# Moving more of the last group's convolution heads into the trailing phase, and the wait that guards reuse of the pair-product buffer

A Trainium2 kernel in raw Bass, reviewed for correctness before it was run.

## The reference

~~~python
import numpy as np
import jax
import jax.numpy as jnp
def _softmax(x, axis=-1):
    return jax.nn.softmax(x, axis=axis)
def _gelu(x):
    return jax.nn.gelu(x, approximate=True)
def _silu(x):
    return jax.nn.silu(x)
def _sigmoid(x):
    return jax.nn.sigmoid(x)
def _layernorm(x, axis=-1, eps=1e-05):
    m = jnp.mean(x, axis=axis, keepdims=True)
    v = jnp.var(x, axis=axis, keepdims=True)
    return (x - m) / jnp.sqrt(v + eps)
def _scatter_add(tgt, idx, src, axis=0):
    return tgt.at[idx].add(src)
def _segment_sum(src, seg, n):
    return jax.ops.segment_sum(src, seg, n)
kernel_name = 'mk_decoder_preln_d1_seqx_r8_b837f6'
def setup_inputs(seed: int=0):
    np.random.seed(seed)
    _w = jnp.asarray
    def _rec_inputs():
        import jax
        import jax.numpy as jnp
        _rk = jax.random.key(seed)
        x = 0.0003765 + 1 * jax.random.normal(jax.random.fold_in(_rk, 1), (16, 128, 256), jnp.float32)
        _lenS = 128 - jax.random.randint(jax.random.fold_in(_rk, 7), (16,), 0, max(1, 128 // 4) + 1, jnp.int32)
        _lenS2 = 128 - jax.random.randint(jax.random.fold_in(_rk, 8), (16,), 0, max(1, 128 // 4) + 1, jnp.int32)
        _ctx_2048P = jax.random.normal(jax.random.fold_in(_rk, 11), (16, 16, 256), jnp.float32)
        _ctx_2048c = jax.random.dirichlet(jax.random.fold_in(_rk, 511), 0.3 * jnp.ones((16,), jnp.float32), (16, 128))
        _ctx_2048t = jnp.einsum('bsk,bkd->bsd', _ctx_2048c, _ctx_2048P)
        _ctx_2048t = _ctx_2048t * jax.lax.rsqrt(jnp.mean(jnp.square(_ctx_2048t)) + 1e-12) * 0.953939
        ctx_2048 = -0.000292821 + 1.00034 * (_ctx_2048t + 0.3 * jax.random.normal(jax.random.fold_in(_rk, 611), (16, 128, 256), jnp.float32))
        return (x, ctx_2048)
    x, ctx_2048 = _rec_inputs()
    def _L0_attn_setup():
        import jax, jax.numpy as jnp
        import numpy as np
        B, S, H_DIM = (2, 256, 256)
        N_HEADS, D_HEAD = (16, 128)
        key = jax.random.key(seed)
        k1, k2, k3 = jax.random.split(key, 3)
        x = jax.random.normal(k1, (B, S, H_DIM), dtype=jnp.float32)
        w_qkv = jax.random.normal(k2, (H_DIM, 3 * N_HEADS * D_HEAD), dtype=jnp.float32) * 0.02
        w_o = jax.random.normal(k3, (N_HEADS * D_HEAD, H_DIM), dtype=jnp.float32) * 0.02
        return {'x': x, 'w_qkv': w_qkv, 'w_o': w_o}
    _L0_attn_all = _L0_attn_setup()
    _L0_attn_in = {k: v for k, v in _L0_attn_all.items() if k in ('w_qkv', 'w_o')}
    del _L0_attn_all
    def _L0_xattn_setup():
        import jax, jax.numpy as jnp
        import numpy as np
        key = jax.random.key(seed)
        k1, k2, k3, k4, k5 = jax.random.split(key, 5)
        B, D_MODEL, L = (2, 128, 256)
        HEAD_DIM = 8
        H = D_MODEL // HEAD_DIM
        return {'k': jax.random.normal(k1, (B, D_MODEL, L), dtype=jnp.float32), 'v': jax.random.normal(k2, (B, D_MODEL, L), dtype=jnp.float32), 'q': jax.random.normal(k3, (B, D_MODEL, L), dtype=jnp.float32), 'ssm_kernel': jax.random.normal(k4, (H, L), dtype=jnp.float32), 'D': jax.random.normal(k5, (H,), dtype=jnp.float32), 'head_dim': HEAD_DIM}
    _L0_xattn_all = _L0_xattn_setup()
    _L0_xattn_in = {k: v for k, v in _L0_xattn_all.items() if k in ('ssm_kernel', 'D')}
    del _L0_xattn_all
    def _L0_ffn_setup():
        import jax, jax.numpy as jnp
        import numpy as np
        def binarize_weight(w):
            alpha = jnp.mean(jnp.abs(w), axis=tuple(range(1, w.ndim)), keepdims=True)
            bw = jnp.where(w >= 0, 1.0, -1.0) * alpha
            return jax.lax.stop_gradient(bw - w) + w
        key = jax.random.key(seed)
        k1, k2, k3 = jax.random.split(key, 3)
        in_features, out_features = (256, 256)
        x = jax.random.normal(k1, (8, 256, in_features), dtype=jnp.float32)
        std = np.sqrt(2.0 / out_features).astype(np.float32)
        weight = jax.random.normal(k2, (out_features, in_features), dtype=jnp.float32) * std
        bias = jax.random.normal(k3, (out_features,), dtype=jnp.float32) * 0.01
        return {'x': x, 'weight': weight, 'bias': bias}
    _L0_ffn_all = _L0_ffn_setup()
    _L0_ffn_in = {k: v for k, v in _L0_ffn_all.items() if k in ('weight', 'bias')}
    del _L0_ffn_all
    return {'x': x, 'ctx_2048': ctx_2048, 'L0_attn_w_qkv': _L0_attn_in['w_qkv'], 'L0_attn_w_o': _L0_attn_in['w_o'], 'L0_xattn_ssm_kernel': _L0_xattn_in['ssm_kernel'], 'L0_xattn_D': _L0_xattn_in['D'], 'L0_ffn_weight': _L0_ffn_in['weight'], 'L0_ffn_bias': _L0_ffn_in['bias']}
def reference(x, ctx_2048, L0_attn_w_qkv, L0_attn_w_o, L0_xattn_ssm_kernel, L0_xattn_D, L0_ffn_weight, L0_ffn_bias):
    import jax
    import jax.numpy as jnp
    def _L0_attn_ref(x, w_qkv, w_o):
        import jax, jax.numpy as jnp
        import numpy as np
        B, S, H_DIM = (2, 256, 256)
        N_HEADS, D_HEAD = (16, 128)
        b, s, _ = x.shape
        qkv = jnp.einsum('bsh,hf->bsf', x, w_qkv)
        qkv = qkv.reshape(b, s, 3, N_HEADS, D_HEAD)
        q, k, v = (qkv[:, :, 0], qkv[:, :, 1], qkv[:, :, 2])
        q = q.transpose(0, 2, 1, 3)
        k = k.transpose(0, 2, 1, 3)
        v = v.transpose(0, 2, 1, 3)
        scores = jnp.einsum('bhqd,bhkd->bhqk', q, k) / jnp.sqrt(jnp.float32(D_HEAD))
        probs = jax.nn.softmax(scores, axis=-1)
        values = jnp.einsum('bhqk,bhkd->bhkd', probs, v)
        values = values.transpose(0, 2, 1, 3).reshape(b, s, N_HEADS * D_HEAD)
        out = jnp.einsum('bsf,fh->bsh', values, w_o)
        return out
    def _L0_xattn_ref(k, v, q, ssm_kernel, D, head_dim):
        import jax, jax.numpy as jnp
        import numpy as np
        B, HD, L = k.shape
        H = HD // head_dim
        fft_size = 2 * L
        k_ = k.reshape(B, H, head_dim, L)
        v_ = v.reshape(B, H, head_dim, L)
        q_ = q.reshape(B, H, head_dim, L)
        kv = jnp.einsum('bhil,bhjl->bijhl', k_, v_)
        kv_f = jnp.fft.rfft(kv, n=fft_size)
        kernel_f = jnp.fft.rfft(ssm_kernel, n=fft_size)
        y = jnp.fft.irfft(kv_f * kernel_f, n=fft_size)[..., :L]
        out = y + kv * D[None, None, None, :, None]
        out = jnp.einsum('bijhl,bhil->bjhl', out, q_)
        out = jnp.transpose(out, (0, 2, 1, 3)).reshape(B, H * head_dim, L)
        return out.astype(k.dtype)
    def _L0_ffn_ref(x, weight, bias):
        import jax, jax.numpy as jnp
        import numpy as np
        def binarize_weight(w):
            alpha = jnp.mean(jnp.abs(w), axis=tuple(range(1, w.ndim)), keepdims=True)
            bw = jnp.where(w >= 0, 1.0, -1.0) * alpha
            return jax.lax.stop_gradient(bw - w) + w
        bw = binarize_weight(weight)
        return jnp.einsum('bsi,oi->bso', x, bw) + bias
    x = x + _L0_attn_ref(_layernorm(x, axis=-1), L0_attn_w_qkv, L0_attn_w_o)
    x = x + _L0_xattn_ref(ctx_2048, ctx_2048, _layernorm(x, axis=-1), L0_xattn_ssm_kernel, L0_xattn_D, 8)
    x = x + _L0_ffn_ref(_layernorm(x, axis=-1), L0_ffn_weight, L0_ffn_bias)
    return x
_drawn_inputs = setup_inputs
def setup_inputs(seed=0):
    import zlib
    import numpy as np
    out = dict(_drawn_inputs(seed))
    spreads = {}
    factors = {'L0_ffn_bias': 200.0}
    for name, (base, spread) in spreads.items():
        noise = np.random.default_rng([zlib.crc32(name.encode()), seed]).standard_normal(out[name].shape)
        drawn = base * np.exp(spread * noise) if base else spread * noise
        out[name] = jnp.asarray(drawn.astype(out[name].dtype))
    for name, factor in factors.items():
        out[name] = (out[name] * factor).astype(out[name].dtype)
    return out
~~~

## The kernel before

This version passed the check below.

Parts that the change does not touch are left out, as marked.

~~~python
import concourse.bass as bass
from concourse import mybir
from contextlib import ExitStack
F32 = mybir.dt.float32
FR = mybir.dt.float32r
ALU = mybir.AluOpType
ACT = mybir.ActivationFunctionType
AX = mybir.AxisListType
def decoder_layer(nc, x, ctx_in, w_qkv, w_o, ssm, skip, w_lin, bias, out):
    P = 128
    NSEQ, SEQ, DM = x.shape
    HD = P
    HEADS = w_o.shape[0] // HD
    PAIRS = HEADS // 2
    KC = DM // P
    NB = 4
    GROUPS = NSEQ // NB
    LAST = GROUPS - 1
    TOK = NB * SEQ
    SCALE = float(HD) ** -0.5
    EPS = 1e-5
    CH = ssm.shape[0]
    CI = P // CH
    TRI = CI * (CI + 1) // 2
    OFF = [i * CI - i * (i - 1) // 2 for i in range(CI)]
    QH = CH // 4
    VBUF = 4
    OWN = {(7, 0): ("ctx", 0), (7, 1): ("ctx", 1)}
    for h, at in enumerate([(10, 2), (11, 1), (11, 2), (11, 3), (12, 0), (12, 1), (12, 2), (12, 3), (13, 2), (13, 3),
                            (14, 2), (14, 3), (15, 0), (15, 1), (15, 2), (15, 3)]):
        OWN[at] = ("conv", h)
    FORMER = {(5, 0): ("ln2", 0), (5, 2): ("ln2", 1), (10, 3): ("back", 0),
              (11, 0): ("back", 1), (13, 0): ("ln3", 0), (13, 1): ("ln3", 1), (14, 0): ("lin", 0), (14, 1): ("lin", 1)}
    LATE = dict(zip([(0, 1), (0, 2), (0, 3), (1, 1), (1, 3), (2, 1), (2, 3), (3, 0)], [("conv", h) for h in range(8, CH)]))
    USES = {"first": {**OWN, (6, 2): ("lin_w", 0)}, "middle": {**OWN, **FORMER},
            "last": {at: use for at, use in {**OWN, **FORMER}.items() if use not in LATE.values()},
            "after": {**LATE, (5, 0): ("ln2", 0), (5, 1): ("ln2", 1), (10, 0): ("back", 0), (10, 1): ("back", 1),
                      (11, 0): ("ln3", 0), (11, 1): ("lin", 0), (12, 0): ("ln3", 1), (12, 1): ("lin", 1)}}
    MIX_EARLY = {5: [("gate", 0, 0), ("gate", 0, 1)], 6: [("mix", 0, 0)], 7: [("mix", 0, 1)], 8: [("gate", 2, 2)],
                 9: [("mix", 2, 1)], 10: [("mix", 3, 1)]}
    MIX_LATE = {5: [("gate", 0, 2)], 6: [("mix", 1, 0), ("mix", 1, 1)], 7: [("gate", 2, 0), ("gate", 2, 1)],
                8: [("mix", 2, 0)], 9: [("mix", 3, 0)]}
    GATE_POOL = {6: [(1, 0), (1, 1)], 7: [(1, 2)], 8: [(3, 0)], 9: [(3, 1), (3, 2)]}
    def bank_turn(kind, g, use):
        first, middle = len(USES["first"]), len(USES["middle"])
        before = 0 if kind == "first" else (g - 1) * middle + first
        if kind == "after":
            before -= middle - len(USES["last"])
        order = [USES[kind][at] for at in sorted(USES[kind])]
        return before + order.index(use) + 1
    def runs(kind, h):
        return {"first": h >= 0, "middle": True, "last": True, "after": h < 0}[kind]
    ctx = ExitStack()
    with ctx:
        def sb(name, shape, dt=F32):
            return ctx.enter_context(nc.sbuf_tensor(name, [P] + shape, dt))
        def bank(name):
            return ctx.enter_context(nc.psum_tensor(name, [P, 512], F32))
        def sem(name):
            return ctx.enter_context(nc.semaphore(name))
        ident = sb("ident", [P])
        zero = sb("zero", [1])
        one = sb("one", [1])
        zero_r = sb("zero_r", [1], FR)
        one_r = sb("one_r", [1], FR)
        minus_half = sb("minus_half", [NB])
        toeplitz = sb("toeplitz", [CH, 2 * P])
        wv_hi = sb("wv_hi", [KC, HEADS * HD], FR)
        wv_lo = sb("wv_lo", [KC, HEADS * HD], FR)
        wo_hi = sb("wo_hi", [HEADS, DM], FR)
        wo_lo = sb("wo_lo", [HEADS, DM], FR)
        lin_hi = sb("lin_hi", [KC, DM], FR)
        lin_lo = sb("lin_lo", [KC, DM], FR)
        bias_sb = sb("bias_sb", [DM])
        w_raw = sb("w_raw", [2, 2, KC, HD])
        w_hi = sb("w_hi", [2, 2, KC, HD], FR)
        w_lo = sb("w_lo", [2, 2, KC, HD], FR)
        inputs = sb("inputs", [2, NB, DM])
        x_in, ctx_sb = inputs[:, 0], inputs[:, 1]
        xT_hi = sb("xT_hi", [KC, TOK], FR)
        xT_lo = sb("xT_lo", [KC, TOK], FR)
        qk = sb("qk", [2, 2, TOK])
        probs = sb("probs", [NB, SEQ])
        neg_max = sb("neg_max", [2, NB])
        row_sum = sb("row_sum", [2, NB])
        row_inv = sb("row_inv", [2, NB])
        probs_hi = sb("probs_hi", [2, NB, SEQ], FR)
        probs_lo = sb("probs_lo", [2, NB, SEQ], FR)
        v_sb = sb("v_sb", [VBUF, TOK])
        vals_hi = sb("vals_hi", [TOK], FR)
        vals_lo = sb("vals_lo", [TOK], FR)
        ctx_T = sb("ctx_T", [KC, CH, NB, CI])
        kv_mem = sb("kv_mem", [2 * KC * QH * NB * TRI])
        kv = kv_mem[:, :].rearrange("p (r c h b t) -> p r c h b t", r=2, c=KC, h=QH, b=NB)
        conv = sb("conv", [KC, CH, NB, TRI])
        def as_gated(flat):
            return flat.rearrange("p (n j i) -> p n j i", j=CI, i=CI)
        gated0 = as_gated(kv_mem[:, 0:KC * CH * CI * CI])
        gated1 = sb("gated1", [KC * CH, CI, CI])
        gated2 = as_gated(inputs[:, :, :, :].rearrange("p r b n -> p (r b n)"))
        GATED = {"middle": [gated0, gated1, gated0, gated1], "last": [gated0, gated1, gated0, gated1],
                 "after": [gated0, gated1, gated0, gated2]}
        x2 = sb("x2", [NB, DM])
        ln = sb("ln", [NB, DM])
        ln2_T = sb("ln2_T", [KC, CH, NB, CI])
        ln3_hi = sb("ln3_hi", [KC, TOK], FR)
        ln3_lo = sb("ln3_lo", [KC, TOK], FR)
        y = sb("y", [NB, DM])
        stats = sb("stats", [3, NB, 6])
        mv = sb("mv", [3, NB, 2])
        veps = sb("veps", [3, NB])
        rstd = sb("rstd", [3, NB])
        pace = sb("pace", [4])
        flat0 = gated1[:, :, :, :].rearrange("p n j i -> p (n j i)")
        flat1 = kv_mem
        WB = KC * 2 * HD
        wv_sb = flat0[:, 0:2 * WB].rearrange("p (r c n) -> p r c n", r=2, c=KC)
        wo_sb = flat0[:, 2 * WB:4 * WB].rearrange("p (r h n) -> p r h n", r=2, h=2)
        lin_sb = flat1[:, 0:WB].rearrange("p (o n) -> p o n", o=KC)
        lin_bin = flat1[:, WB:2 * WB].rearrange("p (o n) -> p o n", o=KC)
        alpha = sb("alpha", [KC])
        pad_sb = flat1[:, 2 * WB:2 * WB + 3 * P]
        skip_sb = sb("skip_sb", [1])
        pad_dram = nc.dram_tensor("padded_kernel", [CH, 3 * P], F32, kind="Internal")
        rows_dram = nc.dram_tensor("toeplitz_rows", [P, CH, 2 * P], F32, kind="Internal")
        bank_qk = [bank("bank_q"), bank("bank_k")]
        bank_s, bank_v, bank_c = bank("bank_s"), bank("bank_v"), bank("bank_c")
        bank_o = [bank("bank_o0"), bank("bank_o1")]
        bank_x = bank("bank_x")
        x_loaded = [sem("x_loaded0"), sem("x_loaded1")]
        x2_loaded, ctx_loaded = sem("x2_loaded"), sem("ctx_loaded")
        w_loaded = [sem("w_loaded0"), sem("w_loaded1")]
        prep_loaded = [sem("prep_loaded0"), sem("prep_loaded1")]
        lin_loaded, ssm_loaded = sem("lin_loaded"), sem("ssm_loaded")
        pad_stored, rows_stored, toeplitz_loaded = sem("pad_stored"), sem("rows_stored"), sem("toeplitz_loaded")
        y_free = sem("y_free")
        ln_stats = [sem(f"ln_stats{k}") for k in range(3)]
        ln_mv = [sem(f"ln_mv{k}") for k in range(3)]
        ln_var = [sem(f"ln_var{k}") for k in range(3)]
        ln_rstd = [sem(f"ln_rstd{k}") for k in range(3)]
        ln_ready = [sem(f"ln_ready{k}") for k in range(3)]
        xT_done, xT_hi_ready, xT_ready = sem("xT_done"), sem("xT_hi_ready"), sem("xT_ready")
        w_hi_ready, w_ready = sem("w_hi_ready"), sem("w_ready")
        qk_done = [sem("q_done"), sem("k_done")]
# ... lines 145 to 150 left out
        att_done, x2_summed = sem("att_done"), sem("x2_summed")
        x_written, x_read = sem("x_written"), sem("x_read")
        x_hi_ready = sem("x_hi_ready")
        kv_ready = sem("kv_ready")
# ... lines 155 to 161 left out
                eng.wait_ge(signal, count)
        def gate_part(eng, kind, b, part):
            pc = conv[:, :, :, b].rearrange("p c h t -> p (c h) t")
            qc = ln2_T[:, :, :, b].rearrange("p c h i -> p (c h) i")
            o = GATED[kind][b]
            if part < 2:
                for i in (range(3), range(3, CI))[part]:
                    last = eng.tensor_tensor(o[:, :, i:CI, i], pc[:, :, OFF[i]:OFF[i] + CI - i],
                                             qc[:, :, i:i + 1].to_broadcast([P, KC * CH, CI - i]), ALU.mult)
            else:
                for j in range(CI - 1):
                    last = eng.tensor_tensor(o[:, :, j, j + 1:CI], pc[:, :, OFF[j] + 1:OFF[j] + CI - j],
                                             qc[:, :, j + 1:CI], ALU.mult)
            return last
        x_dram = x.rearrange("(g b) s d -> g s b d", b=NB)
        ctx_dram = ctx_in.rearrange("(g b) s d -> g s b d", b=NB)
        out_dram = out.rearrange("(g b) s d -> g s b d", b=NB)
        w_dram = w_qkv.rearrange("(c p) (m n) -> m p c n", p=P, m=3)
        wo_dram = w_o.rearrange("(h d) n -> d h n", d=HD)
        lin_dram = w_lin.rearrange("(o p) n -> p o n", p=P)
        block = ctx.enter_context(nc.Block())
        @block.sync
        def _(sp):
            def load_head(g, h):
                after(sp, w_ready, g * HEADS + h - 1)
                for m in range(2):
                    sp.dma_start(w_raw[:, h % 2, m], w_dram[m, :, :, h * HD:(h + 1) * HD]).then_inc(w_loaded[h % 2], 16)
            def load_x(g):
                for s in range(2):
                    sp.dma_start(x_in[:, 2 * s:2 * s + 2], x_dram[g, :, 2 * s:2 * s + 2]).then_inc(x_loaded[s], 16)
            def load_prep(p):
                after(sp, prep_ready, 2 * (p - 1))
                sp.dma_start(wv_sb[:, p % 2], w_dram[2, :, :, 2 * p * HD:(2 * p + 2) * HD]).then_inc(prep_loaded[p % 2], 16)
                sp.dma_start(wo_sb[:, p % 2], wo_dram[:, 2 * p:2 * p + 2, :]).then_inc(prep_loaded[p % 2], 16)
            def store_y(kind, g):
                p = g - 1
                for s in range(2):
                    sp.wait_ge(x_read, bank_turn(kind, g, ("lin", s)))
                    sp.dma_start(out_dram[p, :, 2 * s:2 * s + 2], y[:, 2 * s:2 * s + 2]).then_inc(y_free, 16)
            def toeplitz_part(n):
                if n == 0:
                    sp.wait_ge(pad_ready, 1)
                    sp.dma_start(pad_dram[:, :], pad_sb[0:CH, :]).then_inc(pad_stored, 16)
                elif n == 1:
                    sp.wait_ge(pad_stored, 16)
                    sp.dma_start(rows_dram[:, :, :].rearrange("l h m -> h l m"),
                                 bass.AP(pad_dram, P, [[3 * P, CH], [-1, P], [1, 2 * P]])).then_inc(rows_stored, 16)
                else:
                    sp.wait_ge(rows_stored, 16)
                    sp.dma_start(toeplitz[:, :, :], rows_dram[:, :, :]).then_inc(toeplitz_loaded, 16)
            def group(kind, g, last):
                for h in range(2, HEADS):
                    load_head(g, h)
                    if kind == "first" and h % 2 == 1 and h // 2 + 1 < PAIRS:
                        load_prep(h // 2 + 1)
                    if kind == "first" and h in (4, 6, 8):
                        toeplitz_part(h // 2 - 2)
                    if h == 5 and not last:
                        sp.wait_ge(xT_ready, 2 * g + 2)
                        load_x(g + 1)
                    if h == 10 and not last:
                        sp.wait_ge(x_written, bank_turn(kind, g, ("ctx", 1)))
                        sp.dma_start(ctx_sb[:, :, :], ctx_dram[g + 1]).then_inc(ctx_loaded, 16)
                if not last:
                    load_head(g + 1, 0)
                    load_head(g + 1, 1)
                if kind != "first":
                    sp.wait_ge(y_biased, 2 * g)
                    sp.wait_ge(ln_ready[2], 2 * g)
                    sp.dma_start(x2[:, :, :], x_dram[g]).then_inc(x2_loaded, 16)
                    store_y(kind, g)
            load_x(0)
            load_head(0, 0)
            load_head(0, 1)
            load_prep(0)
            load_prep(1)
            sp.dma_start(ctx_sb[:, :, :], ctx_dram[0]).then_inc(ctx_loaded, 16)
            sp.dma_start(pad_sb[0:CH, P:3 * P], ssm).then_inc(ssm_loaded, 16)
            sp.dma_start(skip_sb[0:CH, :], skip.rearrange("(h a) -> h a", a=1)).then_inc(ssm_loaded, 16)
            sp.dma_start(lin_sb, lin_dram).then_inc(lin_loaded, 16)
            sp.dma_start(bias_sb[:, :], bias.rearrange("(a n) -> a n", a=1).partition_broadcast(P)).then_inc(y_free, 16)
            sp.dma_start(x2[:, :, :], x_dram[0]).then_inc(x2_loaded, 16)
            group("first", 0, False)
            with sp.Fori(1, LAST) as g:
                group("middle", g, False)
            group("last", LAST, True)
            store_y("after", GROUPS)
            sp.wait_ge(y_free, 32 * GROUPS + 16)
        @block.gpsimd
        def _(pool):
            def split_head(g, h):
                r = h % 2
                after(pool, qk_done[1], g * HEADS + h - 1)
                pool.wait_ge(w_loaded[r], g * 16 * HEADS + 32 * (h // 2 + 1))
                raw = w_raw[:, r].rearrange("p m c n -> p (m c n)")
                hi = w_hi[:, r].rearrange("p m c n -> p (m c n)")
                lo = w_lo[:, r].rearrange("p m c n -> p (m c n)")
                nc.gpsimd.tensor_tensor(hi, raw, zero[:, :].to_broadcast([P, 2 * KC * HD]), ALU.add).then_inc(w_hi_ready, 1)
                pool.wait_ge(w_hi_ready, g * HEADS + h + 1)
                nc.gpsimd.tensor_tensor(lo, raw, hi.bitcast(F32), ALU.subtract).then_inc(w_ready, 1)
            def power(k, n, s):
                pool.wait_ge(ln_var[k], 2 * n + s + 1)
                nc.gpsimd.tensor_tensor(rstd[:, k, 2 * s:2 * s + 2], veps[:, k, 2 * s:2 * s + 2],
                                        minus_half[:, 0:2], ALU.pow).then_inc(ln_rstd[k], 1)
            def products(kind, g, q):
                if q < 2:
                    pool.wait_ge(x_read, bank_turn(kind, g, ("ctx", 1)))
                    if q == 0 and kind != "first":
                        pool.wait_ge(mix_ready, 8 * (g - 1) + 6)
                else:
                    pool.wait_ge(x_written, bank_turn(kind, g, ("conv", QH * (q - 1) - 1)))
                for i in range(CI):
                    k_i = ctx_T[:, :, q * QH:(q + 1) * QH, :, i:i + 1].rearrange("p c h b i -> p c (h b) i")
                    k_j = ctx_T[:, :, q * QH:(q + 1) * QH, :, i:CI].rearrange("p c h b i -> p c (h b) i")
                    o = kv[:, q % 2, :, :, :, OFF[i]:OFF[i] + CI - i].rearrange("p c h b t -> p c (h b) t")
                    last = nc.gpsimd.tensor_tensor(o, k_i.to_broadcast([P, KC, QH * NB, CI - i]), k_j, ALU.mult)
                last.then_inc(kv_ready, 1)
            def gate(kind, g, b, part):
                if part == 0:
                    pool.wait_ge(x_read, bank_turn(kind, g, ("ln2", b // 2)))
                    if b == 3 and kind != "after":
                        pool.wait_ge(mix_ready, 8 * (g - 1) + 3)
                last = gate_part(nc.gpsimd, kind, b, part)
                if part == 2:
                    last.then_inc(gated_ready[1], 1)
            def add_bias(kind, g, s):
                if s == 0:
                    pool.wait_ge(y_free, 32 * (g - 1) + 16)
                pool.wait_ge(x_read, bank_turn(kind, g, ("back", s)))
                nc.gpsimd.tensor_tensor(y[:, 2 * s:2 * s + 2], x2[:, 2 * s:2 * s + 2],
                                        bias_sb[:, :].rearrange("p (b n) -> p b n", b=1).to_broadcast([P, 2, DM]),
                                        ALU.add).then_inc(y_biased, 1)
            nc.gpsimd.memset(zero[:, :], 0.0)
            nc.gpsimd.memset(one[:, :], 1.0)
            nc.gpsimd.memset(minus_half[:, :], -0.5).then_inc(consts_ready, 1)
            nc.gpsimd.memset(pad_sb[0:CH, 0:P], 0.0).then_inc(pad_zeroed, 1)
            nc.gpsimd.memset(ident[:, :], 0.0).then_inc(consts_ready, 1)
            pool.wait_ge(consts_ready, 2)
            nc.gpsimd.tensor_tensor(zero_r[:, :], zero[:, :], zero[:, :], ALU.add).then_inc(consts_ready, 1)
            nc.gpsimd.tensor_tensor(one_r[:, :], one[:, :], zero[:, :], ALU.add).then_inc(consts_ready, 1)
            nc.gpsimd.affine_select(out=ident[:, :], in_=ident[:, :], compare_op=ALU.not_equal, fill=1.0,
                                    base=0, pattern=[[-1, P]], channel_multiplier=1).then_inc(consts_ready, 1)
            def group(kind, g, last):
                for t in range(2, HEADS + 2):
                    if kind != "first" and t == 5:
                        power(1, g - 1, 0)
                        power(1, g - 1, 1)
                    if t < HEADS and kind != "after":
                        split_head(g, t)
                    if t >= HEADS and not last:
                        split_head(g + 1, t - HEADS)
                    if kind != "first":
                        for q, part in GATE_POOL.get(t, ()):
                            gate(kind, g, q, part)
                        if t == 12:
                            for s in range(2):
                                power(2, g - 1, s)
                                if kind == "after":
                                    add_bias(kind, g, s)
                            if kind != "after":
                                add_bias(kind, g, 0)
                                add_bias(kind, g, 1)
                    if kind != "after":
                        if t in (10, 11, 13, 14):
                            products(kind, g, (10, 11, 13, 14).index(t))
                    if t == 14 and not last:
                        power(0, g + 1, 0)
                        power(0, g + 1, 1)
            power(0, 0, 0)
            power(0, 0, 1)
            split_head(0, 0)
            split_head(0, 1)
            group("first", 0, False)
            with pool.Fori(1, LAST) as g:
                group("middle", g, False)
            group("last", LAST, True)
            group("after", GROUPS, True)
        @block.scalar
        def _(act):
            def xT_high(g):
                for c in range(KC):
                    act.wait_ge(xT_done, 2 * g + c + 1)
                    after(act, v_done, g * HEADS)
                    nc.scalar.activation(xT_hi[:, c], bank_qk[c][:, :], ACT.Copy).then_inc(xT_hi_ready, 1)
            def save_qk(g, h, m):
                act.wait_ge(qk_done[m], g * HEADS + h + 1)
                after(act, scores_done, g * HEADS + h - 1)
                nc.scalar.activation(qk[:, m, h % 2], bank_qk[m][:, :], ACT.Copy,
                                     scale=(SCALE, 1.0)[m]).then_inc(qk_ready[m], 1)
            def exps(g, h):
                act.wait_ge(max_ready, g * HEADS + h + 1)
                after(act, probs_lo_ready, g * HEADS + h)
                for b in range(NB):
                    last = nc.scalar.activation(probs[:, b], bank_s[:, b * SEQ:(b + 1) * SEQ], ACT.Exp,
                                                bias=neg_max[:, h % 2, b:b + 1], accum_out=row_sum[:, h % 2, b:b + 1])
                last.then_inc(probs_ready, 1)
            def probs_high(g, h):
                act.wait_ge(divided, g * HEADS + h + 1)
                after(act, col_done, g * HEADS + h - 1)
                nc.scalar.activation(probs_hi[:, h % 2], probs[:, :, :], ACT.Copy).then_inc(probs_hi_ready, 1)
            def save_v(g, h):
                act.wait_ge(v_done, g * HEADS + h + 1)
                after(act, vals_lo_ready, g * HEADS + h - VBUF + 1)
                nc.scalar.activation(v_sb[:, h % VBUF], bank_v[:, :], ACT.Copy).then_inc(v_saved, 1)
            def vals_high(g, h):
                act.wait_ge(vals_ready, g * HEADS + h + 1)
                after(act, att_done, g * HEADS + h)
                nc.scalar.activation(vals_hi[:, :], v_sb[:, h % VBUF], ACT.Copy).then_inc(vals_hi_ready, 1)
            def prep_high(p):
                act.wait_ge(prep_loaded[p % 2], 32 * (p // 2 + 1))
                nc.scalar.activation(wv_hi[:, :, 2 * p * HD:(2 * p + 2) * HD], wv_sb[:, p % 2],
                                     ACT.Copy).then_inc(prep_hi_ready, 1)
                nc.scalar.activation(wo_hi[:, 2 * p:2 * p + 2], wo_sb[:, p % 2], ACT.Copy).then_inc(prep_hi_ready, 1)
            def read_bank(kind, g, at):
                what, n = USES[kind].get(at, ("", 0))
                b_h_i = bank_x[:, :].rearrange("p (b h i) -> p b h i", b=NB, h=CH)
                if what == "ctx":
                    after(act, kv_ready, 4 * g)
                    o, i = ctx_T[:, n].rearrange("p h b i -> p b h i"), b_h_i
                elif what == "conv":
                    if n == 0 and kind != "first":
                        for ready in gated_ready:
                            act.wait_ge(ready, 2 * g)
                    o = conv[:, :, n].rearrange("p c b t -> p c (b t)")
                    i = bank_x[:, 0:KC * NB * TRI].rearrange("p (c n) -> p c n", c=KC)
                elif what == "lin_w":
                    o, i = lin_hi[:, :, :].rearrange("p c n -> p (c n)"), bank_x[:, :]
                elif what == "ln2":
                    half = ln2_T[:, :, :, 2 * n:2 * n + 2].rearrange("p c h b i -> p c b h i")
                    half_bank = bank_x[:, :].rearrange("p (c b h i) -> p c b h i", c=KC, b=2, h=CH)
                    act.wait_ge(x_written, bank_turn(kind, g, (what, n)))
                    nc.scalar.activation(half[:, 0], half_bank[:, 0], ACT.Copy)
                    o, i = half[:, 1], half_bank[:, 1]
                elif what == "ln3":
                    o, i = ln3_hi[:, :, 2 * n * P:(2 * n + 2) * P], bank_x[:, :].rearrange("p (c t) -> p c t", c=KC)
                else:
                    return
                if what != "ln2":
                    act.wait_ge(x_written, bank_turn(kind, g, (what, n)))
                if what in ("lin_w", "ln3"):
                    nc.scalar.activation(o, i, ACT.Copy).then_inc(x_hi_ready, 1)
                else:
                    nc.scalar.activation(o, i, ACT.Copy).then_inc(x_read, 1)
            def group(kind, g, last):
                for t in range(HEADS):
# ... lines 407 to 415 left out
                    if runs(kind, t - 1):
                        exps(g, t - 1)
                    if t == HEADS - 1 and not last:
                        xT_high(g + 1)
                    if runs(kind, t - 2):
                        vals_high(g, t - 2)
                    if kind != "after":
                        save_v(g, t)
                    if kind == "first" and t % 2 == 0 and t // 2 + 2 < PAIRS:
                        prep_high(t // 2 + 2)
                    read_bank(kind, g, (t, 3))
# ... lines 427 to 435 left out
        def _(dve):
# ... lines 437 to 486 left out
            def gate(kind, g, b, part):
                if part == 0:
                    dve.wait_ge(x_read, bank_turn(kind, g, ("ln2", b // 2)))
                    if b == 2:
                        dve.wait_ge(mix_ready, 8 * (g - 1) + (2 if kind == "after" else 4))
                last = gate_part(nc.vector, kind, b, part)
                if part == 2:
                    last.then_inc(gated_ready[0], 1)
            def mix(kind, g, b, c):
                dve.wait_ge(gated_ready[b % 2], 2 * (g - 1) + b // 2 + 1)
                nc.vector.tensor_reduce(out=ln[:, b, c * P:(c + 1) * P].rearrange("p (h j) -> p h j", h=CH),
                                        in_=GATED[kind][b][:, c * CH:(c + 1) * CH], op=ALU.add,
                                        axis=AX.X).then_inc(mix_ready, 1)
            def mixing_piece(kind, g, piece):
                what, b, part = piece
                (gate if what == "gate" else mix)(kind, g, b, part)
            def sum_x2(p, s):
                if s == 0:
# ... lines 505 to 511 left out
            def x3_moments(kind, g, s):
                dve.wait_ge(x_read, bank_turn(kind, g, ("back", s)))
                ln_moments(2, g - 1, x2, s)
            def read_bank(kind, g, at):
# ... lines 516 to 528 left out
                if what == "lin":
                    dve.wait_ge(y_biased, 2 * (g - 1) + s + 1)
                dve.wait_ge(x_written, bank_turn(kind, g, (what, s)))
                t = (y if what == "lin" else x2)[:, 2 * s:2 * s + 2].rearrange("p b n -> p (b n)")
                nc.vector.tensor_tensor(t, bank_x[:, :], t, ALU.add).then_inc(x_read, 1)
            def prep_low(p):
# ... lines 535 to 559 left out
            def group(kind, g, last):
                for t in range(HEADS):
# ... lines 562 to 567 left out
                    if runs(kind, t - 2):
                        probs_low(g, t - 2)
                    if kind != "first" and t == 3:
                        x2_moments(g - 1, 1)
                    if kind != "first" and t == 4:
                        ln_normalise(1, g - 1, x2, 0)
                        ln_normalise(1, g - 1, x2, 1)
                    for piece in MIX_EARLY.get(t, ()) if kind != "first" else ():
                        mixing_piece(kind, g, piece)
                    read_bank(kind, g, (t, 1))
                    if not last and t in (13, 14):
                        ln1_moments(g + 1, t - 13)
                    read_bank(kind, g, (t, 2))
                    if runs(kind, t - 1):
                        row_max(g, t - 1)
                    if t == HEADS - 1 and not last:
                        xT_low(g + 1)
                    if runs(kind, t - 2):
                        weigh(g, t - 2)
                    if kind != "first" and t == 2:
                        sum_x2(g - 1, 0)
                        sum_x2(g - 1, 1)
                        x2_moments(g - 1, 0)
                    if kind != "first" and t == 11:
                        x3_moments(kind, g, 0)
                    if kind != "first" and t == 12:
                        ln_normalise(2, g - 1, x2, 0)
                        ln_normalise(2, g - 1, x2, 1)
                    read_bank(kind, g, (t, 3))
                    if kind == "first":
                        if t % 2 == 1 and t // 2 + 2 < PAIRS:
                            prep_low(t // 2 + 2)
                        if t in (2, 4):
                            binarise(t // 2 - 1)
                    else:
                        for piece in MIX_LATE.get(t, ()):
                            mixing_piece(kind, g, piece)
                        if t == 11:
                            x3_moments(kind, g, 1)
                    if not last:
                        if t == 14:
                            if kind != "first":
                                dve.wait_ge(x_written, bank_turn(kind, g, ("ln3", 1)))
                            ln_normalise(0, g + 1, x_in, 0)
                            ln_normalise(0, g + 1, x_in, 1)
# ... lines 613 to 647 left out
            dve.wait_ge(pad_zeroed, 1)
            nc.vector.tensor_tensor(pad_sb[0:CH, P:P + 1], pad_sb[0:CH, P:P + 1], skip_sb[0:CH, :],
                                    ALU.add).then_inc(pad_ready, 1)
            group("first", 0, False)
# ... lines 652 to 656 left out
        def _(pe):
# ... lines 658 to 671 left out
            def project_qk(g, h, m):
# ... lines 673 to 675 left out
                for c in range(KC):
                    if h == 0 and m == 0:
                        pe.wait_ge(xT_ready, 2 * g + c + 1)
                    last = three(bank_qk[m][:, :], w_hi[:, h % 2, m, c], w_lo[:, h % 2, m, c],
# ... lines 680 to 707 left out
            def output_product(kind, g, h):
# ... lines 709 to 718 left out
                for b in range(NB):
                    s = slice(b * P, (b + 1) * P)
                    last = three(bank_o[b // 2][:, (b % 2) * DM:(b % 2 + 1) * DM], vals_hi[:, s], vals_lo[:, s],
                                 wo_hi[:, h], wo_lo[:, h], False, h == HEADS - 1 and b % 2 == 1)
                last.then_inc(att_done, 1)
            def transpose_next_x(g):
# ... lines 725 to 749 left out
            def convolve(g, h):
                if h % QH == 0:
                    pe.wait_ge(kv_ready, 4 * g + h // QH + 1)
                src = kv[:, (h // QH) % 2, :, h % QH].rearrange("p c b t -> p c (b t)")
                n = NB * TRI
                near, far = toeplitz[:, h, 0:P], toeplitz[:, h, P:2 * P]
# ... lines 756 to 772 left out
            def write_bank(kind, g, at):
                if at not in USES[kind]:
                    return
                what, n = USES[kind][at]
                after(pe, x_read, bank_turn(kind, g, (what, n)) - 1)
                if what == "ln2":
                    pe.wait_ge(ln_ready[1], 2 * (g - 1) + n + 1)
# ... lines 780 to 783 left out
                elif what == "back":
                    if kind == "after":
                        last = back_and_sum(g, n)
                    else:
                        pe.wait_ge(mix_ready, 8 * g)
                        last = back_to_tokens(range(2 * n, 2 * n + 2))
# ... lines 790 to 792 left out
                elif what == "lin":
                    last = linear(n)
                elif what == "conv":
                    if kind == "first" and n == 0:
                        pe.wait_ge(toeplitz_loaded, 16)
                    last = convolve(g - 1 if kind == "after" else g, n)
                else:
                    last = transpose_lin()
                last.then_inc(x_written, 1)
            def group(kind, g, last):
                for t in range(HEADS):
# ... lines 804 to 806 left out
                    if kind != "after":
                        project_qk(g, t, 1)
                    if runs(kind, t - 1) and kind == "after":
                        scores(g, t - 1)
                    write_bank(kind, g, (t, 1))
                    changing = t == HEADS - 1 and not last
                    if runs(kind, t - 3) and not changing:
                        output_product(kind, g, t - 3)
                    if not changing:
                        write_bank(kind, g, (t, 2))
                    if runs(kind, t - 1) and kind != "after":
                        scores(g, t - 1)
                    if changing:
                        transpose_next_x(g + 1)
                        write_bank(kind, g, (t, 2))
                    if runs(kind, t - 2) and not changing:
                        column_sums(g, t - 2)
                    if kind != "after":
# ... lines 825 to 836 left out
_INS = ["x", "ctx_2048", "L0_attn_w_qkv", "L0_attn_w_o", "L0_xattn_ssm_kernel", "L0_xattn_D", "L0_ffn_weight",
        "L0_ffn_bias"]
def kernel(**inputs):
# ... lines 840 to 845 left out
    for name in _INS:
        a = _np.ascontiguousarray(inputs[name])
        arrays[f"in_{name}"] = a
        args.append(nc.dram_tensor(f"in_{name}", a.shape, _mybir.dt.from_np(a.dtype), kind="ExternalInput").ap())
    args.append(nc.dram_tensor("out_0", inputs["x"].shape, _mybir.dt.float32, kind="ExternalOutput").ap())
# ... lines 851 to 854 left out
~~~

## The change

The last group's second-layer convolutions share one PSUM bank with other work. This version defers heads 6 to 15, where it used to defer 8 to 15, into the "after" phase, whose early steps have free bank turns. `LATE` gains two positions, (1, 2) and (3, 1). Because head 7 now runs late, the GpSimd wait that protects the second half of `kv` takes its count from the "after" schedule when the head it needs has been deferred.

~~~diff
--- before.py
+++ after.py
@@ -30,9 +30,10 @@
                             (14, 2), (14, 3), (15, 0), (15, 1), (15, 2), (15, 3)]):
         OWN[at] = ("conv", h)
     FORMER = {(5, 0): ("ln2", 0), (5, 2): ("ln2", 1), (10, 3): ("back", 0),
               (11, 0): ("back", 1), (13, 0): ("ln3", 0), (13, 1): ("ln3", 1), (14, 0): ("lin", 0), (14, 1): ("lin", 1)}
-    LATE = dict(zip([(0, 1), (0, 2), (0, 3), (1, 1), (1, 3), (2, 1), (2, 3), (3, 0)], [("conv", h) for h in range(8, CH)]))
+    LATE = dict(zip([(0, 1), (0, 2), (0, 3), (1, 1), (1, 2), (1, 3), (2, 1), (2, 3), (3, 0), (3, 1)],
+                    [("conv", h) for h in range(6, CH)]))
     USES = {"first": {**OWN, (6, 2): ("lin_w", 0)}, "middle": {**OWN, **FORMER},
             "last": {at: use for at, use in {**OWN, **FORMER}.items() if use not in LATE.values()},
             "after": {**LATE, (5, 0): ("ln2", 0), (5, 1): ("ln2", 1), (10, 0): ("back", 0), (10, 1): ("back", 1),
                       (11, 0): ("ln3", 0), (11, 1): ("lin", 0), (12, 0): ("ln3", 1), (12, 1): ("lin", 1)}}
@@ -268,9 +269,11 @@
                     pool.wait_ge(x_read, bank_turn(kind, g, ("ctx", 1)))
                     if q == 0 and kind != "first":
                         pool.wait_ge(mix_ready, 8 * (g - 1) + 6)
                 else:
-                    pool.wait_ge(x_written, bank_turn(kind, g, ("conv", QH * (q - 1) - 1)))
+                    use = ("conv", QH * (q - 1) - 1)
+                    late = kind == "last" and use in LATE.values()
+                    pool.wait_ge(x_written, bank_turn("after", g + 1, use) if late else bank_turn(kind, g, use))
                 for i in range(CI):
                     k_i = ctx_T[:, :, q * QH:(q + 1) * QH, :, i:i + 1].rearrange("p c h b i -> p c (h b) i")
                     k_j = ctx_T[:, :, q * QH:(q + 1) * QH, :, i:CI].rearrange("p c h b i -> p c (h b) i")
                     o = kv[:, q % 2, :, :, :, OFF[i]:OFF[i] + CI - i].rearrange("p c h b t -> p c (h b) t")
~~~

## The check

The check is the build for the chip, then a run in the instruction-level simulator with its race detector on. The run must end, and the outputs must be finite and agree with the reference within bounds. The ways it can end:

A. it passes
B. a data race: two accesses to the same memory (SBUF, PSUM or DRAM) that nothing orders, a PSUM bank conflict among them
C. a semaphore race: a wait that different increments can meet, or an increment or clear that is not ordered with a wait and can change what the wait sees
D. deadlock or hang: instructions wait on each other for ever, whether the build finds the cycle, the simulator stops, or the run times out
E. NaN or inf turns up in an output or on the way
F. wrong values: finite, but they differ from the reference by more than the check allows
G. a read of memory that was never written or still holds another tile's data, or an access out of bounds
H. the build refuses the kernel: no space, an operand or instruction that the hardware rules do not allow, or a check of the builder such as low-precision accumulation
I. the chip stops the program with an error

## The review, before the run

**Sizes.** NSEQ=16 and NB=4, so GROUPS=4 and LAST=3. HEADS=16, CH=16, QH=4. The order of bank uses is fixed by `USES`.

**Bank counts.** `USES["first"]` has 18+1=19 entries and "middle" has 18+8=26. "last" now has 26-10=16, and "after" has 10+8=18.
- Before "after" starts, 19+2·26+16=87 turns have been taken.
- `bank_turn` gives 3·26+19-(26-16)=87, which agrees.
- In "after", head 6 sits at (0,1) as turn 88 and head 7 at (0,2) as turn 89.
- The call passes `g + 1` = 4 = GROUPS, so the value waited for is right.
- The ten positions and ten heads of the `zip` match, and no key collides with the other "after" entries.

**Bank handover.** `write_bank` waits `x_read` for its turn minus one, and the readers wait `x_written` for their turn. Both derive from `USES`, so the shift stays consistent. The new positions use the same (t,1) and (t,2) calls as existing entries.

**kv reuse.** Quarter 3 overwrites `kv[:, 1]`, which holds heads 4 to 7. The wait on head 7 is the correct hazard, and taking the late turn prevents an overwrite before heads 6 and 7 are convolved. Quarter 2 needs head 3, which is not late.

**conv reuse.** The "after" gates wait for `x_read` at the "ln2" turn. That turn follows all ten late convolutions in bank order, so they see complete data.

**Least trusted place: where GpSimd stands when it makes the new wait.** GpSimd executes its stream in order. In `group("last", 3, True)` the steps run t=2 to 17, and each step up to t=15 does `split_head(g, t)` before any `products`.
- At t=14 it splits head 14, which brings `w_ready` to 3·16+15=63.
- It then enters `products("last", 3, 3)` and waits `x_written >= 89`.
- `split_head(3, 15)` belongs to t=15, behind that wait.

TensorE is also in order. Every "last" use is now at (14, 1) or earlier, because (14,2), (14,3) and all of t=15 are late. TensorE can therefore raise `x_written` to 87 at most inside "last".

To reach turn 89 it must finish t=15 of "last" and enter "after". But t=15 calls `project_qk(g, t, 1)` under `kind != "after"`, which reads `w_hi[:, h % 2, m, c]` and `w_lo` for head 15. Only `split_head(3, 15)` produces those, raising `w_ready` to 64. The wait lines inside `project_qk` are not shown, but the earlier version passed with the race detector on, so that read must be ordered behind the split.

The cycle is closed: GpSimd at t=14 waits for head 7 in "after"; TensorE cannot reach "after" without the head 15 weights; those weights stand behind the blocked wait on GpSimd.

No other engine breaks it. SP's `load_head(3, 15)` waits only for `w_ready` 62 and has already loaded the raw weights. ScalarE and VectorE raise neither `w_ready` nor `x_written`. In the earlier version head 7 was at (12, 3) of the same group, so the t=14 wait was met well before head 15 mattered.

**Earlier failures.** The "first" and "middle" schedules are unchanged, so nothing new happens before the last group. Shapes, dtypes, allocation and arithmetic are untouched. Moving the late quarter-3 products after `split_head(3, 15)`, for example to the end of the last group, would remove the cycle.

Chances: A 2%, B 1%, C 1%, D 94%, E 0.5%, F 0.5%, G 0.5%, H 0.5%, I 0%.

Forecast: D

## The result

The version deadlocked.

~~~text
DeadlockException: Deadlock detected!
simulate(): machine quiescent with 15 timeline(s) still parked — deadlock:
  core 0 I-2184: parked on SemWait { wait: SyncWait { sync_type: semaphore, id: 134, ant_name: Some("q_done"), wait_mode: sem_ge_imm, wait_value: Some(64), wait_reg: None }, receive_overhead_ns: 4 }
  core 0 I-3295: parked on SemWait { wait: SyncWait { sync_type: semaphore, id: 144, ant_name: Some("probs_hi_ready"), wait_mode: sem_ge_imm, wait_value: Some(62), wait_reg: None }, receive_overhead_ns: 7 }
  core 0 I-3297: parked on DeviceAcquire { device: Engine { engine: DVE, component: WAIT_STAGE }, role: OTHER, parts: DeviceParts { mask: 65535, mode: 0 } }
  core 0 I-3299: parked on DeviceAcquire { device: Engine { engine: DVE, component: WAIT_STAGE }, role: OTHER, parts: DeviceParts { mask: 65535, mode: 0 } }
  core 0 I-332: parked on SemWait { wait: SyncWait { sync_type: semaphore, id: 154, ant_name: Some("x_read"), wait_mode: sem_ge_imm, wait_value: Some(103), wait_reg: None }, receive_overhead_ns: 0 }
  core 0 I-6081: parked on SemWait { wait: SyncWait { sync_type: semaphore, id: 133, ant_name: Some("w_ready"), wait_mode: sem_ge_imm, wait_value: Some(64), wait_reg: None }, receive_overhead_ns: 12 }
  core 0 I-899: parked on SemWait { wait: SyncWait { sync_type: semaphore, id: 153, ant_name: Some("x_written"), wait_mode: sem_ge_imm, wait_value: Some(89), wait_reg: None }, receive_overhead_ns: 35 }
  core 0 I-900: parked on DeviceAcquire { device: Engine { engine: Pool, component: WAIT_STAGE }, role: OTHER, parts: DeviceParts { mask: 65535, mode: 0 } }
  core 0 I-901: parked on DeviceAcquire { device: Engine { engine: Pool, component: WAIT_STAGE }, role: OTHER, parts: DeviceParts { mask: 65535, mode: 0 } }
  core 0 I-902: parked on DeviceAcquire { device: Engine { engine: Pool, component: WAIT_STAGE }, role: OTHER, parts: DeviceParts { mask: 65535, mode: 0 } }
  core 0 I-903: parked on DeviceAcquire { device: Engine { engine: Pool, component: WAIT_STAGE }, role: OTHER, parts: DeviceParts { mask: 65535, mode: 0 } }
  core 0 I-904: parked on DeviceAcquire { device: Engine { engine: Pool, component: WAIT_STAGE }, role: OTHER, parts: DeviceParts { mask: 65535, mode: 0 } }
  core 0 I-905: parked on DeviceAcquire { device: Engine { engine: Pool, component: WAIT_STAGE }, role: OTHER, parts: DeviceParts { mask: 65535, mode: 0 } }
  core 0 I-906: parked on DeviceAcquire { device: Engine { engine: Pool, component: WAIT_STAGE }, role: OTHER, parts: DeviceParts { mask: 65535, mode: 0 } }
[cut]
~~~

## The repair

A later version passed the same check. Against the failing version:

~~~diff
--- before.py
+++ after.py
@@ -319,20 +319,21 @@
                         if t == 12:
                             for s in range(2):
                                 power(2, g - 1, s)
                                 if kind == "after":
                                     add_bias(kind, g, s)
                             if kind != "after":
                                 add_bias(kind, g, 0)
                                 add_bias(kind, g, 1)
                     if kind != "after":
-                        if t in (10, 11, 13, 14):
-                            products(kind, g, (10, 11, 13, 14).index(t))
+                        steps = (10, 11, 13, HEADS + 1) if kind == "last" else (10, 11, 13, 14)
+                        if t in steps:
+                            products(kind, g, steps.index(t))
                     if t == 14 and not last:
                         power(0, g + 1, 0)
                         power(0, g + 1, 1)
             power(0, 0, 0)
             power(0, 0, 1)
             split_head(0, 0)
             split_head(0, 1)
             group("first", 0, False)
             with pool.Fori(1, LAST) as g:
~~~

## Why

The GpSimd stream makes a wait whose only release lies behind work that comes later in that same stream.

**What changed.** `LATE` now holds heads 6 to 15, so `USES["last"]` loses ("conv", 6) and ("conv", 7). Before, head 7 was written at (12, 3) of the last group. Now it is written at (0, 2) of "after".

In `products("last", 3, 3)`, `use` is ("conv", 7) and `late` is true, so the wait becomes `bank_turn("after", 4, ("conv", 7))`. The bank turns taken before "after" are 19 + 2·26 + 16 = 87. Head 6 has turn 88 and head 7 turn 89. The printed wait is `x_written` at 89.

**Waiter, in GpSimd order.** In `group("last", 3, True)`:
1. At t=14, `split_head(3, 14)` brings `w_ready` to 3·16+15 = 63.
2. Still at t=14, `products(kind, g, 3)` waits for `x_written` 89. This is I-899, and the Pool instructions I-900 to I-906 queue behind it.
3. At t=15, `split_head(3, 15)` would bring `w_ready` to 64. It is not reached.

**Holder, in TensorE order.**
1. The last bank use of "last" is ("lin", 1) at (14, 1), turn 87.
2. At t=15 it projects head 15, which needs `w_hi` and `w_lo` of that head.
3. Only afterwards, in "after" at t=0, does it write turns 88 and 89.

I-6081 is parked on `w_ready` 64, which fits step 2. So TensorE waits for GpSimd's t=15 split, and GpSimd waits at t=14 for a turn that TensorE takes after that projection.

**The other lines are consequences.** `save_qk(3, 15, 0)` needs `q_done` 3·16+15+1 = 64, so I-2184 fits ScalarE. I-332 waits for `x_read` 103. In "after", ten convolutions take turns 88 to 97, two "ln2" 98 and 99, two "back" 100 and 101, ("ln3", 0) 102 and ("lin", 0) 103. That is the first wait of the final `store_y("after", GROUPS)`. SP is therefore past `store_y("last", 3)`, which needed `x_read` 87. Every bank turn of "last" had been written and read. I-3295, with DVE instructions parked beside it, waits on `probs_hi_ready` 62, which ScalarE produces.

**The repair.** `steps = (10, 11, 13, HEADS + 1) if kind == "last" else (10, 11, 13, 14)`, with the two lines that use it, moves the last group's fourth product to t=17. `split_head(3, 15)` at t=15 now comes first. TensorE can project head 15, enter "after" and write turns 88 and 89; heads 6 and 7 need no new products. Head 12, the first to need `kv_ready` 16, has turn 94, after the wait is met.

This cures the cycle. The wait for head 7 stays, so `kv[:, 1]` is still protected. "first" and "middle" keep t=14, where head 7 is written in the same group. All the other lines of the repair's hunk are context.

**Not settled.** The wait on `w_ready` inside `project_qk` is in lines left out, and the message names no engine for I-6081, I-2184 or I-332. Those attributions come from the counts. The message is also cut: it announces 15 parked timelines and prints 14.

## On a chip

Yes, very likely: the two waits are ordinary semaphore waits in in-order streams, so on a chip the kernel would hang until the run times out. This rests on the code and on the Trainium skill's page "Debugging Trainium Hangs", which names an unsatisfiable set of semaphore waits as a cause of hangs; a chip run was not run.

## The review in hindsight

The review was right, and the letter matches. The deciding step was to ask where in GpSimd's own stream the new wait stands, after finding the awaited number correct: "`split_head(3, 15)` belongs to t=15, behind that wait." With TensorE limited to turn 87 inside "last", that closed the cycle. The tool printed both numbers it predicted, `x_written` 89 and `w_ready` 64. The change it suggested, placing the products after that split, is what the repair does.

One detail lay outside the printed lines. The review argued, soundly, from `project_qk(g, t, 1)`, the visible key projection. The parked wait on `q_done` 64 shows that head 15's query projection had not finished either, so TensorE most likely stopped there. The cycle is the same.

## What to carry to other kernels

When work moves to a later phase, a guard that is retargeted to it needs at least two checks: that the count is right, and that the waiting engine has already issued everything the signalling engine needs to get there. Here the count of 89 was correct and the wait still could not be met. List, in code order, what stands behind the new wait in its own stream, and look for any of it among what the signalling engine needs before the awaited point, directly or through a third engine. If something is found, one remedy is to move the guarded work past it and keep the guard, as the passing version did; check then that nothing before the awaited point needs the moved work.
